# A change to a kernel

A Trainium2 kernel in raw Bass. Each change is traced through the code before it is run; then its result is given, and at the end why.

## The inputs

The reference program's inputs, by name, type and shape:

~~~text
L0_attn_x: float32 [16, 256, 128]
L0_attn_w_qkv: float32 [128, 384]
L0_attn_w_out: float32 [128, 128]
L0_attn_b_out: float32 [128]
L0_attn_proj: float32 [16, 8, 32]
L0_ffn_router_w: float32 [8, 128]
L0_ffn_router_b: float32 [8]
L0_ffn_temperature: float32 [1]
L0_ffn_wg: float32 [8, 128, 256]
L0_ffn_wp: float32 [8, 128, 256]
L0_ffn_wo: float32 [8, 256, 128]
~~~

## The kernel

This version passes the check below. Parts that the changes do not touch are left out, as marked.

~~~python
from contextlib import ExitStack
import concourse.bass as bass
from concourse import mybir
F32 = mybir.dt.float32
F32R = mybir.dt.float32r
I32 = mybir.dt.int32
ALU = mybir.AluOpType
ACT = mybir.ActivationFunctionType
AX_X = mybir.AxisListType.X
P = 128
LN_EPS = 1e-5
DEN_EPS = 1e-6
GATE_EPS = 1e-8
SINKHORN_ITERS = 3
SQRT_TABLE = "sqrt_and_others"
EXP_LN_TABLE = "natural_log_exp_and_others"
def build_program(nc, x, wqT, wkT, wv, w_out, b_out, proj, router_wT, router_b, temperature, w_expert, out):
    D = wv.shape[0]
    NT = x.shape[1] // D
    NB = NT // 2
    HEADS, F = 16, proj.shape[1]
    HD = D // HEADS
    E = router_wT.shape[1]
    FF = w_expert.shape[2] // 3
    FC = FF // P
    FEAT = HEADS * F
    CH = FEAT // P
    HC = HEADS // CH
    VC = HC * HD
    AUG = VC + HC
    TOPK = 2
    ST = 256
    SLOT_TILES = (NT * P * TOPK - E) // ST + E
    LOOP = 6
    GROUP = 4
    NG = NT // GROUP
    BY_ACT = 2
    LOOP_FROM = 2
    LINKS = 8
    EARLY = 14
    FLIGHT = 4
    PER_TWO = 10
    LEAD = 1
    YR = 16
    DX = D + 16
    USED = D + 2
    SPARE = SLOT_TILES * ST
    TOKENS = NT * P
    slots_x = nc.dram_tensor("slots_x", [SLOT_TILES * ST, DX], F32, kind="Internal").ap()
    rows_y = nc.dram_tensor("rows_y", [SLOT_TILES * ST + TOPK * TOKENS, D], F32, kind="Internal").ap()
    with ExitStack() as ctx:
        def sb(name, shape, dt=F32):
            return ctx.enter_context(nc.sbuf_tensor(name, shape, dt))
        def sem(name):
            return ctx.enter_context(nc.semaphore(name))
        ident = sb("ident", [P, P])
        ones = sb("ones", [P, P])
        earlier = sb("earlier", [P, P])
        earlier_r, ones_r = sb("earlier_r", [P, P], F32R), sb("ones_r", [P, P], F32R)
        head_of_row = sb("head_of_row", [P, HEADS])
# ... lines 61 to 66 left out
        gap = sb("gap", [P, 2 * SLOT_TILES])
        acc = sb("acc", [P, NT, D])
        xn = sb("xn", [P, NT, DX])
        v_aug = sb("v_aug", [P, NT, CH * AUG])
        wqT_sb, wkT_sb, wv_sb, w_out_sb = (sb(n, [P, D]) for n in ("wqT_sb", "wkT_sb", "wv_sb", "w_out_sb"))
# ... lines 72 to 95 left out
        W = NT * E
# ... lines 97 to 102 left out
        gate_sum, gate_inv, best_rank = (sb(n, [P, NT]) for n in ("gate_sum", "gate_inv", "best_rank"))
        top = [sb(f"top{k}", [P, NT]) for k in range(TOPK)]
        chosen = [sb(f"chosen{k}", [P, W]) for k in range(TOPK)]
        is_best, ranked = (sb(n, [P, W]) for n in ("is_best", "ranked"))
        mask = sb("mask", [P, W], F32R)
        top_sum, top_inv = sb("top_sum", [P, NT]), sb("top_inv", [P, NT])
        second_weight = sb("second_weight", [P, NT])
        prefix, start = (sb(n, [P, E, NT]) for n in ("prefix", "start"))
        position, picked = sb("position", [P, W]), [sb(f"picked{k}", [P, W]) for k in range(TOPK)]
# ... lines 112 to 128 left out
        bank = [ctx.enter_context(nc.psum_tensor(f"bank{i}", [P, 512], F32)) for i in range(8)]
        V_BANK, Z_BANK, QT_BANK, KV_BANK, ROUTE_BANK = 0, 1, 5, 6, 7
        ND = CH * AUG
# ... lines 132 to 140 left out
        xnT_ready, xnT_copied, scores_ready, base_added = (
            sem(n) for n in ("xnT_ready", "xnT_copied", "scores_ready", "base_added"))
# ... lines 143 to 150 left out
        attT_ready, attT_copied, proj_ready, acc_added = (
            sem(n) for n in ("attT_ready", "attT_copied", "proj_ready", "acc_added"))
# ... lines 153 to 161 left out
        scattered = [sem(f"scattered{i}") for i in range(FLIGHT)]
# ... lines 163 to 165 left out
        meta_set, weights_set, bias_added = sem("meta_set"), sem("weights_set"), sem("bias_added")
# ... lines 167 to 171 left out
        added_by_pool, added_by_dve = sem("added_by_pool"), sem("added_by_dve")
        out_stored = sem("out_stored")
        N_FEATURE_WEIGHTS, N_WEIGHTS = 3, 5
        def routing_tile(j):
            return (j % 2) * NB + j // 2
        def by_tile(t):
            return t[:, :].rearrange("p (i e) -> p i e", e=E)
        def by_expert(t):
            return t[:, :].rearrange("p (e i) -> p i e", e=E)
        def wide(t, n):
            return t[:, :].unsqueeze(2).broadcast_to([P, t.shape[1], n])
        def over_tiles(t, n):
            return t[:, :].unsqueeze(1).broadcast_to([P, n, t.shape[1]])
        def xnT(j):
            return v_aug[:, j, 0:P]
        def xnT_group(g):
            return v_aug[:, g * GROUP:(g + 1) * GROUP, 0:P]
        def v_group(g):
            return v_aug[:, g * GROUP:(g + 1) * GROUP, :].rearrange("p j (c a) -> p (j c) a", a=AUG)
        def by_token_tile(t):
            return t.rearrange("p (j d) -> p j d", d=P)
        def v_bank(g):
            return bank[(KV_BANK, V_BANK)[g % 2]]
        def qT_bank(h, route):
            return QT_BANK if h == 0 or route else ROUTE_BANK
        def late(v, n):
            return not isinstance(v, int) or v >= n
        def attend_early(engine, step, ahead_of_last=None):
            step(-1, -1, 1, back=False, tail=False, route=True)
            step(0, 0, 0, tail=False, route=True)
            for b in range(1, EARLY):
                if b == EARLY - 1 and ahead_of_last:
                    ahead_of_last()
                step(b, b // 2, b % 2)
        def attend_late(step):
            for b in range(EARLY, NB + 1):
                step(b, b // 2, b % 2, front=b + 1 < NB, back=b < NB)
        def ahead(n, q, r):
            return LOOP * q + r + n, q + (r + n) // LOOP, (r + n) % LOOP
        def y_tile(r, t):
            return xn[:, 2 * (r % YR) + t, 0:D]
        def y_plane(k, g):
            whole = (xn, w_tile)[k][:, :, :].rearrange("p j d -> p (j d)")
            return whole[:, g * GROUP * D:(g + 1) * GROUP * D]
        def in_token_order(t, col):
            return t[:, :, col].rearrange("p (n two) -> p two n", two=2)
        def in_routing_order(t):
            return t[:, :].rearrange("p (two n) -> p two n", two=2)
        def store_group(engine, g, added, before):
            engine.wait_ge(added, TOPK * (before + 1))
            cols = slice(g * GROUP * D, (g + 1) * GROUP * D)
            engine.dma_start(out[:, cols], acc[:, g * GROUP:(g + 1) * GROUP, :].rearrange("p j d -> p (j d)"))\
                .then_inc(out_stored, 16)
        def combine(engine, k, g, added, before):
            engine.wait_ge(plane_landed[k][g], 16)
            if k == 1:
                engine.wait_ge(added, TOPK * before + 1)
            tiles = acc[:, g * GROUP:(g + 1) * GROUP, :].rearrange("p j d -> p (j d)")
            engine.tensor_tensor(tiles, y_plane(k, g), tiles, ALU.add).then_inc(added, 1)
        def exists(k):
            return not isinstance(k, int) or k < SLOT_TILES
        def experts(engine, step):
            for k in range(LOOP):
                step(k // LOOP, k % LOOP)
            last = (SLOT_TILES - LOOP + 1) // LOOP
            with engine.Fori(1, last) as q:
                for r in range(LOOP):
                    step(q, r)
            for k in range(LOOP * last, SLOT_TILES):
                step(k // LOOP, k % LOOP)
        block = ctx.enter_context(nc.Block())
        @block.sync
        def _(sp):
            for g in range(NG):
                cols = slice(g * GROUP * D, (g + 1) * GROUP * D)
                sp.dma_start(acc[:, g * GROUP:(g + 1) * GROUP, :].rearrange("p j d -> p (j d)"),
                             x[:, cols]).then_inc(x_landed[g], 16)
            for dst, src in ((wv_sb[:, :], wv), (w_out_sb[:, :], w_out), (b_out_sb[:, :], b_out.broadcast_to([P, D])),
                             (router_b_sb[:, :], router_b.broadcast_to([P, E])),
                             (temp_sb[:, :], temperature.broadcast_to([P, 1]))):
                sp.dma_start(dst, src).then_inc(weights_landed, 16)
            sp.wait_ge(zeros_set, 1)
            ZR = ST * SLOT_TILES // P
            for r in range(0, ZR, 2):
                rows = slots_x.rearrange("(p r) d -> p (r d)", p=P)
                sp.dma_start(rows[:, r * DX:(r + 2) * DX], zeros).then_inc(zeros_landed, 16)
            expert_reg = sp.alloc_register("expert_reg")
            xs = slots_x.rearrange("(k t p) d -> k p t d", t=2, p=P)
            def load_rows(k, q, r):
                if late(k, LOOP):
                    sp.wait_ge(y_copied, k - LOOP + 1)
                sp.dma_start(x_tile[r][:, :, :],
                             xs[bass.ds(k, 1), :, :, 0:USED].rearrange("a p t d -> (a p) t d"))\
                    .then_inc(rows_landed[r], 16)
            def load_weights(k, q, r):
                sp.reg_load(expert_reg, expert_i[0:1, bass.ds(k, 1)])
                e = bass.ds(sp.snap(expert_reg, min_val=0, max_val=E - 1), 1)
                if late(k, LOOP):
                    sp.wait_ge(y_ready, k - LOOP + 1)
                sp.dma_start(w_tile[:, r, :], w_expert[e, :, :].rearrange("a p n -> (a p) n"))\
                    .then_inc(w_landed[r], 16)
            def expert_step(q, r):
                weights, rows = ahead(LOOP - 1, q, r), ahead(4, q, r)
                if exists(weights[0]) and late(weights[0], LOOP):
                    load_weights(*weights)
                if exists(rows[0]):
                    load_rows(*rows)
            sp.wait_ge(zeros_landed, 16 * (ST * SLOT_TILES // P // 2))
            sp.wait_ge(experts_ready, 1)
            for k in range(LOOP):
                load_weights(*ahead(k, 0, 0))
            for i in range(FLIGHT):
                sp.wait_ge(scattered[i], 16 * NT * TOPK // FLIGHT)
            for k in range(4):
                load_rows(*ahead(k, 0, 0))
            experts(sp, expert_step)
            for n in range(YR):
                r = (SLOT_TILES + n) % YR
                sp.wait_ge(y_sent[r], 2 * 16 * len(range(r, SLOT_TILES, YR)))
            planes = rows_y[SPARE:SPARE + TOPK * TOKENS, :].rearrange("(k p j) d -> k p (j d)", k=TOPK, p=P)
            for n in range(NG // 2):
                for g in (n, NG // 2 + n):
                    for k in range(TOPK):
                        sp.dma_start(y_plane(k, g), planes[k, :, g * GROUP * D:(g + 1) * GROUP * D])\
                            .then_inc(plane_landed[k][g], 16)
            for g in range(NG // 2):
                store_group(sp, g, added_by_pool, g)
            sp.wait_ge(out_stored, 16 * NG)
        @block.gpsimd
        def _(pool):
            def row_after(k):
                pool.iota(xn[:, :, D], pattern=[[1, NT]], base=SPARE + k * TOKENS, channel_multiplier=NT,
                          allow_small_or_imprecise_dtypes=True).then_inc(meta_set, 1)
            pool.memset(head_of_row[:, :], 1.0).then_inc(head_set, 1)
            pool.memset(eps_tile[:, :], LN_EPS).then_inc(consts_set, 1)
            pool.memset(ones[:, :], 1.0).then_inc(consts_set, 1)
            pool.wait_ge(head_set, 1)
            pool.affine_select(out=head_of_row[:, :], in_=head_of_row[:, :], compare_op=ALU.is_ge, fill=0.0, base=0,
                               pattern=[[-HD, HEADS]], channel_multiplier=1).then_inc(head_set, 1)
            pool.memset(zeros, 0.0).then_inc(zeros_set, 1)
            pool.wait_ge(head_set, 2)
            pool.affine_select(out=head_of_row[:, :], in_=head_of_row[:, :], compare_op=ALU.is_ge, fill=0.0,
                               base=HD - 1, pattern=[[HD, HEADS]], channel_multiplier=-1).then_inc(head_set, 1)
            pool.memset(ident[:, :], 0.0).then_inc(zeros_set, 1)
            pool.memset(xn[:, :, D:DX], 0.0).then_inc(zeros_set, 1)
            pool.memset(earlier[:, :], 1.0).then_inc(zeros_set, 1)
            pool.memset(scan_keep[:, :, :], 1.0).then_inc(zeros_set, 1)
            pool.wait_ge(zeros_set, 5)
            pool.affine_select(out=ident[:, :], in_=ident[:, :], compare_op=ALU.not_equal, fill=1.0, base=0,
                               pattern=[[-1, P]], channel_multiplier=1).then_inc(ident_set, 1)
            pool.affine_select(out=earlier[:, :], in_=earlier[:, :], compare_op=ALU.is_ge, fill=0.0, base=-1,
                               pattern=[[1, P]], channel_multiplier=-1).then_inc(consts_set, 1)
            pool.wait_ge(consts_set, 3)
            pool.tensor_copy(earlier_r[:, :], earlier[:, :]).then_inc(consts_set, 1)
            pool.tensor_copy(ones_r[:, :], ones[:, :]).then_inc(consts_set, 1)
            row_after(0)
            pool.iota(spare_row[:, :], pattern=[[P, 2 * SLOT_TILES]], base=0, channel_multiplier=1,
                      allow_small_or_imprecise_dtypes=True).then_inc(consts_set, 1)
            pool.memset(scan_keep[:, :, 0:1], 0.0).then_inc(consts_set, 1)
            pool.iota(rank_of_expert[:, :], pattern=[[-1, E]], base=E, channel_multiplier=0,
                      allow_small_or_imprecise_dtypes=True).then_inc(consts_set, 1)
            pool.iota(tile_number[:, :, :], pattern=[[ST, SLOT_TILES], [0, E]], base=0, channel_multiplier=0,
                      allow_small_or_imprecise_dtypes=True).then_inc(consts_set, 1)
            for g in range(NG):
                pool.wait_ge(rstd_done, g + 1)
                for t in range(GROUP - BY_ACT):
                    j = g * GROUP + t
                    ins = pool.tensor_scalar(xn[:, j, 0:D], acc[:, j, :], moments[:, j, 0:1], rstd[:, j:j + 1],
                                             ALU.subtract, ALU.mult)
                ins.then_inc(xn_by_pool, 1)
            for g in range(NG):
                cols = slice(g * GROUP * P, (g + 1) * GROUP * P)
                pool.wait_ge(xnT_copied, g + 1)
                pool.tensor_copy(by_token_tile(xnT_high[:, cols]), xnT_group(g)).then_inc(xnT_rounded, 1)
# ... lines 346 to 348 left out
                    .then_inc(xnT_split, 1)
            def set_ones(g):
                pool.wait_ge(v_ready, g + 1)
                pool.wait_ge(xnT_split, g + 1)
                pool.memset(v_group(g)[:, :, VC:AUG], 1.0).then_inc(ones_set, 1)
            def half_tile(n):
                return n // 2, slice(n % 2 * D // 2, (n % 2 + 1) * D // 2)
            def add_xn(n):
                j, cols = half_tile(n)
                pool.tensor_tensor(acc[:, j, cols], acc[:, j, cols], xn[:, j, cols], ALU.add).then_inc(base_added, 1)
            def add_bias(g):
                tiles = acc[:, g * GROUP:(g + 1) * GROUP, :]
                pool.tensor_tensor(tiles, tiles, over_tiles(b_out_sb, GROUP), ALU.add).then_inc(bias_added, 1)
            pool.wait_ge(weights_landed, 16 * N_WEIGHTS)
            pool.wait_ge(xn_by_pool, NG)
            pool.wait_ge(xn_by_act, NG)
            for g in range(NG - 2):
                set_ones(g)
                add_bias(g)
            pool.wait_ge(gates_exped, 1)
            parts = by_tile(gate_exp)
            for n in range(3):
                half, to = E >> (n + 1), (gate_half, gate_quarter, gate_sum)[n]
                if n >= 1:
                    pool.wait_ge(gates_summed, n)
                to = to[:, :].rearrange("p (i e) -> p i e", e=half)
                pool.tensor_tensor(to, parts[:, :, 0:half], parts[:, :, half:2 * half], ALU.add).then_inc(gates_summed, 1)
                parts = to
            pool.wait_ge(gates_summed, 3)
            pool.tensor_scalar(gate_sum[:, :], gate_sum[:, :], GATE_EPS, None, ALU.add).then_inc(gates_summed, 1)
            for g in range(NG - 2, NG):
                set_ones(g)
            pool.wait_ge(zeros_landed, 16 * (ST * SLOT_TILES // P // 2))
            pool.wait_ge(weights_set, TOPK)
            for k in range(TOPK):
                pool.wait_ge(slots_ready, k + 1)
                pool.wait_ge(bias_added, NG - 2)
                if k == 1:
                    pool.wait_ge(base_added, NT)
                    for i in range(FLIGHT):
                        pool.wait_ge(scattered[i], 16 * NT // FLIGHT)
                    for g in range(NG - 2, NG):
                        add_bias(g)
                    row_after(1)
                    pool.tensor_copy(in_token_order(xn, D + 1), in_routing_order(second_weight)).then_inc(meta_set, 1)
                    pool.wait_ge(meta_set, 3)
                for j in range(NT):
                    i = routing_tile(j)
                    n = k * NT + j
                    if n >= FLIGHT:
                        pool.wait_ge(scattered[n % FLIGHT], 16 * (n // FLIGHT))
                    pool.wait_ge(z_shifted, 4 * LOOP_FROM - LEAD + 8 * n // PER_TWO)
                    pool.indirect_dma_start(slots_x, bass.IndirectOffsetOnAxis(slot_i[k][:, i:i + 1], 0),
                                            xn[:, j, :], None).then_inc(scattered[n % FLIGHT], 16)
                    add_xn(n)
            def send_rows(k):
                pool.wait_ge(y_copied, k + 1)
                for t in range(2):
                    pool.indirect_dma_start(rows_y, bass.IndirectOffsetOnAxis(row_i[:, k, t:t + 1], 0), y_tile(k, t), None)\
                        .then_inc(y_sent[k % YR], 16)
                    pool.memset(gap[:, 2 * k + t:2 * k + t + 1], 0.0)
            pool.wait_ge(acc_added, EARLY - 1)
            for k in range(SLOT_TILES):
                send_rows(k)
            pool.wait_ge(acc_added, GROUP // 2 * (NG // 2))
            for n in range(NG // 2):
                for k in range(TOPK):
                    combine(pool, k, n, added_by_pool, n)
        CONSTS = 9
        @block.tensor
        def _(pe):
            def feature_weights():
                pe.wait_ge(diag_ready, 1)
                diag = proj_diag[:, :, :].rearrange("p h f -> p (h f)")
                pe.matmul(bank[2][:, :], wkT_sb[:, :], diag, start=True, stop=True).then_inc(w_feat_ready, 1)
                pe.matmul(bank[3][:, :], wqT_sb[:, :], diag, start=True, stop=True).then_inc(w_feat_ready, 1)
            def keep_warm(n, free_bank):
                for _ in range(n):
                    pe.matmul(bank[free_bank][:, 0:P], ones[:, :], ones[:, :], start=True, stop=True)
            def transposes(g):
                if g >= 2:
                    pe.wait_ge(xnT_copied, g - 1)
                pe.wait_ge(xn_by_pool, g + 1)
                pe.wait_ge(xn_by_act, g + 1)
                for t in range(GROUP):
                    mm = pe.transpose(bank[g % 2][:, t * P:(t + 1) * P], xn[:, g * GROUP + t, 0:D], ident[:, :])
                mm.then_inc(xnT_ready, 1)
            def router(g):
                pe.wait_ge(xnT_copied, g + 1)
                for t in range(GROUP):
                    j = g * GROUP + t
                    i = routing_tile(j)
                    mm = pe.matmul(bank[ROUTE_BANK][:, i * E:(i + 1) * E], xnT(j),
                                   router_sb[:, :], start=True, stop=True)
                mm.then_inc(scores_ready, 1)
            pe.wait_ge(consts_set, 2)
# ... lines 445 to 453 left out
            def xT(t, f, half):
                return t[:, (2 * f + half) * P:(2 * f + half + 1) * P]
            def z(n, f):
                if n == 0:
                    pe.wait_ge(xnT_split, f // 2 + 1)
                if late(f, 1):
                    pe.wait_ge(z_shifted, 4 * f + n - 3)
                to, half, qk = bank[Z_BANK + n][:, :], n % 2, n // 2
                pe.matmul(to, xT(xnT_high, f, half), w_feat_high[:, qk, :], start=True, stop=False)
                pe.matmul(to, xT(xnT_high, f, half), w_feat_low[:, qk, :], start=False, stop=False)
                pe.matmul(to, xT(xnT_low, f, half), w_feat_high[:, qk, :], start=False, stop=True).then_inc(z_ready, 1)
            def values(g):
                if g == 0:
# ... lines 467 to 469 left out
                for t in range(GROUP):
                    mm = pe.matmul(v_bank(g)[:, t * P:(t + 1) * P], xnT(g * GROUP + t), wv_sb[:, :], start=True, stop=True)
                mm.then_inc(v_ready, 1)
            def kv(b, par):
# ... lines 474 to 476 left out
                if late(b, 1):
                    pe.wait_ge(att_ready, b)
                if isinstance(b, int) and b == EARLY:
                    pe.wait_ge(y_copied, SLOT_TILES)
                for c in range(CH):
# ... lines 482 to 485 left out
            def qT(h, b, par, route):
                pe.wait_ge(feat_ready, 4 * b + 3 + h)
                if h == 1 and route:
                    pe.wait_ge(qT_copied, 2 * b + 1)
                elif h == 1:
                    pe.wait_ge(slots_ready, TOPK)
                    pe.wait_ge(qT_copied, 2 * b)
                elif late(b, 2):
                    pe.wait_ge(acc_added, b - 1)
                for c in range(CH):
                    mm = pe.transpose(bank[qT_bank(h, route)][:, c * P:(c + 1) * P],
                                      feat[par][2 + h][:, c * P:(c + 1) * P], ident[:, :])
                mm.then_inc(qT_ready, 1)
            def numden(b, par):
                pe.wait_ge(qT_copied, 2 * b + 2)
                pe.wait_ge(kv_masked, b + 1)
                for h in range(2):
                    for c in range(CH):
                        at = ND + (h * CH + c) * AUG
                        mm = pe.matmul(bank[KV_BANK][:, at:at + AUG], qT_sb[h][:, c * P:(c + 1) * P],
                                       kv_sb[par][:, c, :], start=True, stop=True)
                mm.then_inc(nd_ready, 1)
            def attention_T(b):
                pe.wait_ge(att_ready, b + 1)
                for h in range(2):
                    mm = pe.transpose(bank[V_BANK][:, (2 + h) * P:(3 + h) * P], att[:, h * P:(h + 1) * P],
                                      ident[:, :])
                mm.then_inc(attT_ready, 1)
            def project(b, last, route):
                pe.wait_ge(attT_copied, b + 1)
                if not last:
                    pe.wait_ge(qT_copied, 2 * b + (4 if route else 3))
                for h in range(2):
                    mm = pe.matmul(bank[QT_BANK][:, h * P:(h + 1) * P], attT[:, h * P:(h + 1) * P],
                                   w_out_sb[:, :], start=True, stop=True)
                mm.then_inc(proj_ready, 1)
            def route_link(n):
                part = n % 5
                if n < 0:
                    router(NG - 1)
                elif n >= 5 * SINKHORN_ITERS:
                    if n == 5 * SINKHORN_ITERS + 1:
                        pe.wait_ge(mask_ready, 1)
                        pe.matmul(bank[ROUTE_BANK][:, 0:W], earlier_r[:, :], mask[:, :], start=True, stop=True)
                        pe.matmul(bank[ROUTE_BANK][:, W:2 * W], ones_r[:, :], mask[:, :], start=True, stop=True)\
                            .then_inc(counts_ready, 1)
                elif part == 2:
                    values(2 * (n // 5))
                    pe.wait_ge(row_normed, n // 5 + 1)
                    for h in range(2):
                        mm = pe.transpose(bank[ROUTE_BANK][:, h * P:(h + 1) * P], row_log[:, h * P:(h + 1) * P],
                                          ident[:, :])
                    mm.then_inc(cols_in, 1)
                elif part == 4:
                    values(2 * (n // 5) + 1)
                    pe.wait_ge(col_normed, n // 5 + 1)
                    for h in range(2):
                        mm = pe.transpose(bank[ROUTE_BANK][:, W + h * P:W + (h + 1) * P],
                                          col_log[:, h * P:(h + 1) * P], ident[:, :])
                    mm.then_inc(rows_in, 1)
            def step(b, b_half, par, front=True, back=True, tail=True, route=False):
                f, f_par = b + 1, 1 - par
                link = LINKS * f if route else None
                if route and b < 0:
                    route_link(link - 1)
                if front:
                    z(0, f)
                elif back:
                    keep_warm(6, ROUTE_BANK)
                if route and b >= 0:
                    route_link(link - 1)
                if front:
                    z(1, f)
                if route:
                    for n in range(3):
                        route_link(link + n)
                    z(2, f)
                    route_link(link + 3)
                    route_link(link + 4)
                    z(3, f)
                    route_link(link + 5)
                    route_link(link + 6)
                if back:
                    if route:
                        values(NG - 2)
                        values(NG - 1)
                    kv(b, par)
                if tail:
                    attention_T(b - 1)
                if not front and back:
                    keep_warm(3, ROUTE_BANK)
                if back:
                    qT(0, b, par, route)
                if front and not route:
                    z(2, f)
                if back:
                    qT(1, b, par, route)
                if route and back:
                    route_link(link + LINKS)
                if front and not route:
                    z(3, f)
                if tail:
                    project(b - 1, last=not back, route=route)
                if not front and back:
                    keep_warm(3, Z_BANK)
                if back:
                    numden(b, par)
            pe.wait_ge(xnT_copied, NG)
            pe.wait_ge(w_feat_split, 2)
            attend_early(pe, step)
            def rows_T(k, q, r):
                pe.wait_ge(rows_landed[r], 16 * (q + 1))
                if late(k, 2):
                    pe.wait_ge(xT_low_ready, k - 1)
                for t in range(2):
                    mm = pe.transpose(bank[r % 2][:, t * P:(t + 1) * P], x_tile[r][:, t, 0:D], ident[:, :])
                mm.then_inc(xT_ready, 1)
            def up(k, q, r):
                par = r % 2
# ... lines 605 to 608 left out
                for half in range(2):
                    for c in range(FC):
                        cols = slice(half * FF + c * P, half * FF + (c + 1) * P)
                        to = bank[2 + 2 * half + par][:, c * ST:(c + 1) * ST]
                        pe.matmul(to, w_high[par][:, cols], xT_high[par][:, :], start=True, stop=False)
                        pe.matmul(to, w_high[par][:, cols], xT_low[par][:, :], start=False, stop=False)
                        mm = pe.matmul(to, w_low[par][:, cols], xT_high[par][:, :], start=False, stop=True)
                    mm.then_inc(up_ready, 1)
            def down(k, q, r):
# ... lines 618 to 626 left out
            def expert_step(q, r):
                if exists(ahead(2, q, r)[0]):
                    rows_T(*ahead(2, q, r))
                if exists(ahead(1, q, r)[0]):
                    up(*ahead(1, q, r))
                down(*ahead(0, q, r))
            pe.wait_ge(z_shifted, 4 * (EARLY + 1))
            pe.wait_ge(acc_added, EARLY - 1)
            keep_warm(6, 4)
            rows_T(0, 0, 0)
            rows_T(1, 0, 1)
            keep_warm(4, 4)
            up(0, 0, 0)
            pe.wait_ge(att_ready, EARLY)
            experts(pe, expert_step)
            attend_late(step)
        @block.scalar
        def _(act):
# ... lines 645 to 649 left out
            def root(g):
                act.wait_ge(moments_done, g + 1)
                tiles = slice(g * GROUP, (g + 1) * GROUP)
                act.activation(std[:, tiles], moments[:, tiles, 1], ACT.Sqrt, bias=eps_tile[:, :])\
                    .then_inc(std_done, 1)
            def normalise(g):
                act.wait_ge(shift_done, g + 1)
                for j in range((g + 1) * GROUP - BY_ACT, (g + 1) * GROUP):
                    ins = act.activation(xn[:, j, 0:D], acc[:, j, :], ACT.Identity, bias=shift[:, j:j + 1],
                                         scale=rstd[:, j:j + 1])
                ins.then_inc(xn_by_act, 1)
            def copy_xnT(g):
                act.wait_ge(xnT_ready, g + 1)
                act.copy(xnT_group(g), by_token_tile(bank[g % 2][:, :])).then_inc(xnT_copied, 1)
# ... lines 664 to 679 left out
            def copy_values(g):
                act.wait_ge(v_ready, g + 1)
                act.wait_ge(xnT_split, g + 1)
                act.copy(v_group(g)[:, :, 0:VC], v_bank(g)[:, :].rearrange("p (b v) -> p b v", v=VC)).then_inc(v_copied, 1)
            def copy_qT(h, b, route):
                act.wait_ge(qT_ready, 2 * b + h + 1)
                if late(b, 1):
                    act.wait_ge(nd_ready, b)
                act.copy(qT_sb[h][:, :], bank[qT_bank(h, route)][:, :]).then_inc(qT_copied, 1)
            def copy_attT(b):
                act.wait_ge(attT_ready, b + 1)
                if late(b, 1):
                    act.wait_ge(proj_ready, b)
                act.copy(attT[:, :], bank[V_BANK][:, 2 * P:4 * P]).then_inc(attT_copied, 1)
            def route_link(n):
                it, part = n // 5, n % 5
                if n == 5 * SINKHORN_ITERS:
                    act.wait_ge(rows_in, SINKHORN_ITERS)
                    act.activation(gate_exp[:, :], bank[ROUTE_BANK][:, W:2 * W], ACT.Exp).then_inc(gates_exped, 1)
                elif n < 5 * SINKHORN_ITERS:
                    if part == 0:
                        act.wait_ge(row_shifted, it + 1)
                        act.activation(row_exp[:, :], row_shift[:, :], ACT.Exp).then_inc(row_exped, 1)
                    elif part == 1:
                        act.wait_ge(row_summed, it + 1)
                        act.activation(row_ln[:, :], row_sum[:, :], ACT.Ln).then_inc(row_lned, 1)
                        copy_values(2 * it)
                    elif part == 3:
                        act.wait_ge(col_maxed, it + 1)
                        act.activation(col_exp[:, :], bank[ROUTE_BANK][:, 0:W], ACT.Exp, bias=col_negmax[:, :],
                                       accum_out=col_sum[:, :]).then_inc(col_summed, 1)
                        act.wait_ge(col_summed, it + 1)
                        act.activation(col_ln[:, :], col_sum[:, :], ACT.Ln).then_inc(col_lned, 1)
                        copy_values(2 * it + 1)
            def step(b, b_half, par, front=True, back=True, tail=True, route=False):
                f, f_par = b + 1, 1 - par
                link = LINKS * f if route else None
                def links(*slots):
                    for n in slots:
                        if route:
                            route_link(link + n)
                links(0)
                if front:
                    features(0, f, f_par)
                links(1, 2)
                if front:
                    features(1, f, f_par)
                links(3, 4)
                if route:
                    features(2, f, f_par)
                    links(5, 6, 7)
                if back and route:
                    copy_values(NG - 2)
                    copy_values(NG - 1)
# ... lines 734 to 737 left out
                if back:
                    copy_qT(1, b, route)
                if front and not route:
                    features(2, f, f_par)
                if front:
                    features(3, f, f_par)
            def rows_high(k, q, r):
                act.wait_ge(xT_ready, k + 1)
                if late(k, 2):
                    act.wait_ge(up_ready, 2 * k - 2)
                act.copy(xT_high[r % 2][:, :], bank[r % 2][:, 0:ST]).then_inc(xT_high_ready, 1)
            def weights_high(k, q, r):
                act.wait_ge(w_landed[r], 16 * (q + 1))
                act.copy(w_high[r % 2][:, :], w_tile[:, r, 0:2 * FF]).then_inc(w_high_ready, 1)
            def first_weights_high():
                for k in range(2):
                    weights_high(k, 0, k)
            def relu(k, q, r):
                act.wait_ge(up_ready, 2 * k + 1)
                if late(k, 2):
                    act.wait_ge(hidden_ready, k - 1)
                act.activation(gate_act[r % 2][:, :], bank[2 + r % 2][:, :], ACT.Relu).then_inc(relu_done, 1)
            def expert_step(q, r):
                if exists(ahead(2, q, r)[0]):
                    rows_high(*ahead(2, q, r))
                    weights_high(*ahead(2, q, r))
                if exists(ahead(1, q, r)[0]):
                    relu(*ahead(1, q, r))
            attend_early(act, step, first_weights_high)
            for k in range(2):
                rows_high(k, 0, k)
            relu(0, 0, 0)
            experts(act, expert_step)
            attend_late(step)
            for n in range(NG // 2):
                store_group(act, NG // 2 + n, added_by_dve, n)
        @block.vector
        def _(dve):
            dve.memset(chunk_mask[:, :], 0.0).then_inc(chunk_mask_set, 1)
            dve.wait_ge(chunk_mask_set, 1)
            for m in range(HC):
                rows = slice(F * m, F * (m + 1))
                dve.memset(chunk_mask[rows, HD * m:HD * (m + 1)], 1.0).then_inc(chunk_mask_set, 1)
                dve.memset(chunk_mask[rows, VC + m:VC + m + 1], 1.0).then_inc(chunk_mask_set, 1)
            def statistics(g):
                dve.wait_ge(x_landed[g], 16)
                for t in range(GROUP):
                    ins = dve.bn_stats(stats[:, g * GROUP + t, :], acc[:, g * GROUP + t, :])
                ins.then_inc(stats_done, 1)
                dve.wait_ge(stats_done, g + 1)
                for t in range(GROUP):
                    ins = dve.bn_aggr(moments[:, g * GROUP + t, :], stats[:, g * GROUP + t, :])
                ins.then_inc(moments_done, 1)
            def scale_and_shift(g):
                tiles = slice(g * GROUP, (g + 1) * GROUP)
                dve.wait_ge(std_done, g + 1)
                dve.reciprocal(rstd[:, tiles], std[:, tiles]).then_inc(rstd_done, 1)
                dve.wait_ge(rstd_done, g + 1)
                dve.scalar_tensor_tensor(shift[:, tiles], moments[:, tiles, 0], -1.0, rstd[:, tiles],
                                         ALU.mult, ALU.mult).then_inc(shift_done, 1)
# ... lines 798 to 814 left out
            def args(n):
                return bank[Z_BANK + n][:, :].rearrange("p (h f) -> p h f", f=F)
            def z_max(n, f):
                dve.wait_ge(z_ready, 4 * f + n + 1)
                dve.tensor_reduce(neg_max[n][:, :], args(n), AX_X, ALU.max, negate=True).then_inc(z_negmax, 1)
            def z_shift(n, f):
                dve.wait_ge(z_negmax, 4 * f + n + 1)
                if late(f, 1):
                    dve.wait_ge(feat_ready, 4 * f + n - 3)
                dve.tensor_tensor(z_sb[n][:, :].rearrange("p (h f) -> p h f", f=F), args(n), wide(neg_max[n], F),
                                  ALU.add).then_inc(z_shifted, 1)
            def mask_kv(b, par):
                dve.wait_ge(kv_ready, b + 1)
                if late(b, 2):
                    dve.wait_ge(nd_ready, b - 1)
                dve.tensor_tensor(kv_sb[par][:, :, :], bank[KV_BANK][:, 0:CH * AUG].rearrange("p (c a) -> p c a", c=CH),
                                  over_tiles(chunk_mask, CH), ALU.mult).then_inc(kv_masked, 1)
            nd = bank[KV_BANK][:, ND:ND + 2 * CH * AUG].rearrange("p (c a) -> p c a", a=AUG)
            def denominators(b):
                dve.wait_ge(nd_ready, b + 1)
                dve.tensor_scalar(den[:, :, :], nd[:, :, VC:AUG], DEN_EPS, None, ALU.add).then_inc(den_step, 1)
            def invert(b):
                dve.wait_ge(den_step, 2 * b + 1)
                dve.reciprocal(inv_den[:, :, :], den[:, :, :]).then_inc(den_step, 1)
            def divide(b):
                dve.wait_ge(den_step, 2 * b + 2)
                if late(b, 1):
                    dve.wait_ge(attT_ready, b)
                dve.tensor_tensor(att[:, :].rearrange("p (c m d) -> p c m d", c=2 * CH, m=HC),
                                  nd[:, :, 0:VC].rearrange("p c (m d) -> p c m d", m=HC),
                                  inv_den[:, :, :].unsqueeze(3).broadcast_to([P, 2 * CH, HC, HD]), ALU.mult)\
                    .then_inc(att_ready, 1)
            def add_projection(b):
                dve.wait_ge(proj_ready, b + 1)
                dve.wait_ge(base_added, 4 * b + 4)
                if b == GROUP // 2 * (NG - 2):
                    dve.wait_ge(bias_added, NG)
                tiles = acc[:, bass.ds(2 * b, 2), :]
                dve.tensor_tensor(tiles, bank[QT_BANK][:, 0:2 * P].rearrange("p (t d) -> p t d", t=2), tiles, ALU.add)\
                    .then_inc(acc_added, 1)
            own = [0]
            def settle(ins):
                own[0] += 1
                ins.then_inc(route_step, 1)
                dve.wait_ge(route_step, own[0])
            def choose(k, values):
                settle(dve.tensor_reduce(top[k][:, :], by_tile(values), AX_X, ALU.max))
                settle(dve.tensor_tensor(by_tile(is_best), by_tile(values), wide(top[k], E), ALU.is_equal))
                settle(dve.tensor_tensor(by_tile(ranked), by_tile(is_best), over_tiles(rank_of_expert, NT), ALU.mult))
                settle(dve.tensor_reduce(best_rank[:, :], by_tile(ranked), AX_X, ALU.max))
                settle(dve.tensor_tensor(by_tile(chosen[k]), by_tile(ranked), wide(best_rank, E), ALU.is_equal))
            def route_link(n):
                it, part = n // 5, n % 5
                if n < 5 * SINKHORN_ITERS:
                    if part == 0:
                        if it == 0:
                            dve.wait_ge(scores_ready, NG)
                            settle(dve.scalar_tensor_tensor(
                                by_tile(scores), bank[ROUTE_BANK][:, 0:W].rearrange("p (i e) -> p i e", e=E),
                                inv_temp[:, :], over_tiles(router_b_sb, NT), ALU.mult, ALU.add))
                            src = scores[:, :]
                        else:
                            dve.wait_ge(rows_in, it)
                            src = bank[ROUTE_BANK][:, W:2 * W]
                        src = src.rearrange("p (i e) -> p i e", e=E)
                        settle(dve.tensor_reduce(row_max[:, :], src, AX_X, ALU.max))
                        dve.tensor_tensor(by_tile(row_shift), src, wide(row_max, E), ALU.subtract)\
                            .then_inc(row_shifted, 1)
                    elif part == 1:
                        dve.wait_ge(row_exped, it + 1)
                        dve.tensor_reduce(row_sum[:, :], by_tile(row_exp), AX_X, ALU.add).then_inc(row_summed, 1)
                    elif part == 2:
                        dve.wait_ge(row_lned, it + 1)
                        dve.tensor_tensor(by_tile(row_log), by_tile(row_shift), wide(row_ln, E), ALU.subtract)\
                            .then_inc(row_normed, 1)
                    elif part == 3:
                        dve.wait_ge(cols_in, it + 1)
                        dve.tensor_reduce(col_negmax[:, :], bank[ROUTE_BANK][:, 0:W], AX_X, ALU.max, negate=True)\
                            .then_inc(col_maxed, 1)
                    elif part == 4:
                        dve.wait_ge(col_lned, it + 1)
                        dve.tensor_scalar(col_log[:, :], bank[ROUTE_BANK][:, 0:W], col_negmax[:, :], col_ln[:, :],
                                          ALU.add, ALU.subtract).then_inc(col_normed, 1)
                elif n == 5 * SINKHORN_ITERS:
                    dve.wait_ge(gates_exped, 1)
                    choose(0, gate_exp)
                elif n == 5 * SINKHORN_ITERS + 1:
                    settle(dve.scalar_tensor_tensor(rest[:, :], chosen[0][:, :], -4.0, gate_exp[:, :], ALU.mult, ALU.add))
                    choose(1, rest)
                    dve.tensor_tensor(by_expert(mask), by_tile(chosen[0]), by_tile(chosen[1]), ALU.add).then_inc(mask_ready, 1)
                elif n == 5 * SINKHORN_ITERS + 2:
                    share()
                    place()
            def share():
                dve.wait_ge(gates_summed, 4)
                settle(dve.reciprocal(gate_inv[:, :], gate_sum[:, :]))
                for k in range(TOPK):
                    settle(dve.tensor_tensor(top[k][:, :], top[k][:, :], gate_inv[:, :], ALU.mult))
                settle(dve.scalar_tensor_tensor(top_sum[:, :], top[0][:, :], GATE_EPS, top[1][:, :], ALU.add, ALU.add))
                settle(dve.reciprocal(top_inv[:, :], top_sum[:, :]))
                dve.wait_ge(meta_set, 1)
                dve.tensor_tensor(in_token_order(xn, D + 1), in_routing_order(top[0]), in_routing_order(top_inv), ALU.mult)\
                    .then_inc(weights_set, 1)
                dve.tensor_tensor(second_weight[:, :], top[1][:, :], top_inv[:, :], ALU.mult).then_inc(weights_set, 1)
            def place():
                dve.wait_ge(counts_ready, 1)
# ... lines 921 to 937 left out
                dve.tensor_scalar(expert_i[:, :], expert_f[:, :], float(E - 1), None, ALU.min).then_inc(experts_ready, 1)
            def step(b, b_half, par, front=True, back=True, tail=True, route=False):
                f = b + 1
                link = LINKS * f if route else None
# ... lines 942 to 984 left out
                if tail:
                    add_projection(b - 1)
                if front and not route:
                    z_shift(3, f)
            dve.wait_ge(chunk_mask_set, 1 + 2 * HC)
# ... lines 990 to 994 left out
            def rows_low(k, q, r):
                dve.wait_ge(xT_high_ready, k + 1)
                dve.tensor_tensor(xT_low[r % 2][:, :], bank[r % 2][:, 0:ST], xT_high[r % 2][:, :].bitcast(F32),
                                  ALU.subtract).then_inc(xT_low_ready, 1)
# ... lines 999 to 1014 left out
            def weights_low(k, q, r):
                dve.wait_ge(w_high_ready, k + 1)
                if late(k, 2):
                    dve.wait_ge(up_ready, 2 * k - 2)
                dve.tensor_tensor(w_low[r % 2][:, :], w_tile[:, r, 0:2 * FF], w_high[r % 2][:, :].bitcast(F32),
                                  ALU.subtract).then_inc(w_low_ready, 1)
            def first_weights_low():
                for k in range(2):
                    weights_low(k, 0, k)
# ... lines 1024 to 1030 left out
            attend_early(dve, step, first_weights_low)
            denominators(EARLY - 1)
            invert(EARLY - 1)
            divide(EARLY - 1)
            for k in range(2):
                rows_low(k, 0, k)
            multiply(0, 0, 0)
            dve.wait_ge(base_added, 2 * NT)
            for k in range(SLOT_TILES):
                expert_step(k // LOOP, k % LOOP)
            def combine_group(n):
                dve.wait_ge(acc_added, GROUP // 2 * (NG // 2 + n + 1))
                for k in range(TOPK):
                    combine(dve, k, NG // 2 + n, added_by_dve, n)
            for b in range(EARLY, NB):
                step(b, b // 2, b % 2, front=b + 1 < NB)
            combine_group(0)
            denominators(NB - 1)
            invert(NB - 1)
            divide(NB - 1)
            combine_group(1)
            combine_group(2)
            add_projection(NB - 1)
            combine_group(3)
def kernel(L0_attn_x, L0_attn_w_qkv, L0_attn_w_out, L0_attn_b_out, L0_attn_proj, L0_ffn_router_w, L0_ffn_router_b,
           L0_ffn_temperature, L0_ffn_wg, L0_ffn_wp, L0_ffn_wo):
    import numpy as np
    import concourse.bacc as bacc
    from concourse.bass_utils import run_bass_kernel_spmd
    x = np.asarray(L0_attn_x)
    B, T, D = x.shape
    NT = B * T // P
    w_qkv = np.asarray(L0_attn_w_qkv)
    wg, wp, wo = (np.asarray(a) for a in (L0_ffn_wg, L0_ffn_wp, L0_ffn_wo))
    E, _, FF = wg.shape
    wo_rows = wo.reshape(E, FF // P, P, D).transpose(0, 2, 1, 3).reshape(E, P, FF // P * D)
    arrays = {
        "x_dram": x.reshape(NT, P, D).transpose(1, 0, 2).reshape(P, NT * D),
        "wqT_dram": w_qkv[:, 0:D].T,
        "wkT_dram": w_qkv[:, D:2 * D].T,
        "wv_dram": w_qkv[:, 2 * D:3 * D],
        "w_out_dram": np.asarray(L0_attn_w_out),
        "b_out_dram": np.asarray(L0_attn_b_out).reshape(1, D),
        "proj_dram": np.asarray(L0_attn_proj).reshape(D, -1),
        "router_wT_dram": np.asarray(L0_ffn_router_w).T,
        "router_b_dram": np.asarray(L0_ffn_router_b).reshape(1, E),
        "temperature_dram": np.asarray(L0_ffn_temperature).reshape(1, 1),
        "w_expert_dram": np.concatenate([wg, wp, wo_rows], axis=2),
    }
    arrays = {n: np.ascontiguousarray(a) for n, a in arrays.items()}
    nc = bacc.Bacc("TRN2", target_bir_lowering=False, num_devices=1)
    args = [nc.dram_tensor(n, a.shape, mybir.dt.from_np(a.dtype), kind="ExternalInput").ap() for n, a in arrays.items()]
    out = nc.dram_tensor("out_dram", (P, NT * D), F32, kind="ExternalOutput").ap()
    build_program(nc, *args, out)
    r = run_bass_kernel_spmd(nc, [arrays], core_ids=[0])
    got = np.asarray(r.results[0]["out_dram"])
    return got.reshape(P, NT, D).transpose(1, 0, 2).reshape(B, T, D)
~~~

## The check

Each version is built for the chip and then run in the instruction-level simulator with its race detector on. The run must end, and the outputs must be finite and agree with the reference within bounds. A version can fail by a data race, a semaphore race, a deadlock, NaN or inf, wrong values, a read of memory that it has not written, or a refusal by the build. The simulator fills memory that was never written with NaN and refuses most reads of bytes that still belong to an earlier tile. The race detector takes semaphore waits and drains, with what follows from them, as order. Queue order serves between TensorE's matmuls and transposes, except in the row-tile case below; on another engine it does not order a compute instruction's write after an earlier compute instruction's read, whatever the distance. It also counts as data races, when nothing orders them, two engines on one PSUM bank and 32-partition quadrant, reads included; two matmuls from different row tiles of one tiling mode into one bank and quadrant; and two Pool instructions in which different Q7 cores both read or both write the same 16 partitions, the cores being counted from each operand's start partition. A wait on an engine's compute instruction covers its earlier compute instructions. Most reads of SBUF or PSUM bytes last written under another tensor's name are refused, padding included.

## Change 1, to the kernel above

~~~diff
--- before.py
+++ after.py
@@ -39,6 +39,7 @@
     LINKS = 8
     EARLY = 14
     FLIGHT = 4
+    SETTLED = 24
     PER_TWO = 10
     LEAD = 1
     YR = 16
@@ -296,12 +297,20 @@
                             .then_inc(plane_landed[k][g], 16)
             for g in range(NG // 2):
                 store_group(sp, g, added_by_pool, g)
-            sp.wait_ge(out_stored, 16 * NG)
+            sp.wait_ge(out_stored, 16 * (NG + 1))
         @block.gpsimd
         def _(pool):
-            def row_after(k):
-                pool.iota(xn[:, :, D], pattern=[[1, NT]], base=SPARE + k * TOKENS, channel_multiplier=NT,
-                          allow_small_or_imprecise_dtypes=True).then_inc(meta_set, 1)
+            def row_after(k, first, end):
+                pool.iota(xn[:, first:end, D], pattern=[[1, end - first]], base=SPARE + k * TOKENS + first,
+                          channel_multiplier=NT, allow_small_or_imprecise_dtypes=True).then_inc(meta_set, 1)
+            def second_choice(first, end, part):
+                for i in range(FLIGHT):
+                    pool.wait_ge(scattered[i], 16 * (end // FLIGHT))
+                row_after(1, first, end)
+                halves = slice(first // 2, end // 2)
+                pool.tensor_copy(in_token_order(xn, D + 1)[:, :, halves], in_routing_order(second_weight)[:, :, halves])\
+                    .then_inc(meta_set, 1)
+                pool.wait_ge(meta_set, 3 + 2 * part)
             pool.memset(head_of_row[:, :], 1.0).then_inc(head_set, 1)
             pool.memset(eps_tile[:, :], LN_EPS).then_inc(consts_set, 1)
             pool.memset(ones[:, :], 1.0).then_inc(consts_set, 1)
@@ -324,7 +333,7 @@
             pool.wait_ge(consts_set, 3)
             pool.tensor_copy(earlier_r[:, :], earlier[:, :]).then_inc(consts_set, 1)
             pool.tensor_copy(ones_r[:, :], ones[:, :]).then_inc(consts_set, 1)
-            row_after(0)
+            row_after(0, 0, NT)
             pool.iota(spare_row[:, :], pattern=[[P, 2 * SLOT_TILES]], base=0, channel_multiplier=1,
                       allow_small_or_imprecise_dtypes=True).then_inc(consts_set, 1)
             pool.memset(scan_keep[:, :, 0:1], 0.0).then_inc(consts_set, 1)
@@ -364,7 +373,6 @@
             pool.wait_ge(xn_by_act, NG)
             for g in range(NG - 2):
                 set_ones(g)
-                add_bias(g)
             pool.wait_ge(gates_exped, 1)
             parts = by_tile(gate_exp)
             for n in range(3):
@@ -382,19 +390,13 @@
             pool.wait_ge(weights_set, TOPK)
             for k in range(TOPK):
                 pool.wait_ge(slots_ready, k + 1)
-                pool.wait_ge(bias_added, NG - 2)
-                if k == 1:
-                    pool.wait_ge(base_added, NT)
-                    for i in range(FLIGHT):
-                        pool.wait_ge(scattered[i], 16 * NT // FLIGHT)
-                    for g in range(NG - 2, NG):
-                        add_bias(g)
-                    row_after(1)
-                    pool.tensor_copy(in_token_order(xn, D + 1), in_routing_order(second_weight)).then_inc(meta_set, 1)
-                    pool.wait_ge(meta_set, 3)
                 for j in range(NT):
                     i = routing_tile(j)
                     n = k * NT + j
+                    if k == 1 and j == 0:
+                        second_choice(0, SETTLED, 0)
+                    if k == 1 and j == SETTLED:
+                        second_choice(SETTLED, NT, 1)
                     if n >= FLIGHT:
                         pool.wait_ge(scattered[n % FLIGHT], 16 * (n // FLIGHT))
                     pool.wait_ge(z_shifted, 4 * LOOP_FROM - LEAD + 8 * n // PER_TWO)
@@ -407,9 +409,14 @@
                     pool.indirect_dma_start(rows_y, bass.IndirectOffsetOnAxis(row_i[:, k, t:t + 1], 0), y_tile(k, t), None)\
                         .then_inc(y_sent[k % YR], 16)
                     pool.memset(gap[:, 2 * k + t:2 * k + t + 1], 0.0)
+            pool.wait_ge(base_added, 2 * NT)
+            for g in range(NG):
+                pool.wait_ge(acc_added, min(GROUP // 2 * (g + 1), EARLY - 1))
+                add_bias(g)
             pool.wait_ge(acc_added, EARLY - 1)
             for k in range(SLOT_TILES):
                 send_rows(k)
+            pool.wait_ge(bias_added, NG)
             pool.wait_ge(acc_added, GROUP // 2 * (NG // 2))
             for n in range(NG // 2):
                 for k in range(TOPK):
@@ -556,6 +563,9 @@
                     route_link(link - 1)
                 if front:
                     z(1, f)
+                if front and not route:
+                    z(2, f)
+                    z(3, f)
                 if route:
                     for n in range(3):
                         route_link(link + n)
@@ -576,14 +586,10 @@
                     keep_warm(3, ROUTE_BANK)
                 if back:
                     qT(0, b, par, route)
-                if front and not route:
-                    z(2, f)
                 if back:
                     qT(1, b, par, route)
                 if route and back:
                     route_link(link + LINKS)
-                if front and not route:
-                    z(3, f)
                 if tail:
                     project(b - 1, last=not back, route=route)
                 if not front and back:
@@ -769,8 +775,13 @@
             relu(0, 0, 0)
             experts(act, expert_step)
             attend_late(step)
-            for n in range(NG // 2):
+            for n in range(NG // 2 - 1):
                 store_group(act, NG // 2 + n, added_by_dve, n)
+            act.wait_ge(added_by_dve, TOPK * (NG // 2))
+            for b in range(NB - 2, NB):
+                act.wait_ge(acc_added, b + 1)
+                act.dma_start(out[:, 2 * b * D:2 * (b + 1) * D], acc[:, 2 * b:2 * b + 2, :].rearrange("p j d -> p (j d)"))\
+                    .then_inc(out_stored, 16)
         @block.vector
         def _(dve):
             dve.memset(chunk_mask[:, :], 0.0).then_inc(chunk_mask_set, 1)
@@ -847,7 +858,7 @@
             def add_projection(b):
                 dve.wait_ge(proj_ready, b + 1)
                 dve.wait_ge(base_added, 4 * b + 4)
-                if b == GROUP // 2 * (NG - 2):
+                if b == EARLY - 1:
                     dve.wait_ge(bias_added, NG)
                 tiles = acc[:, bass.ds(2 * b, 2), :]
                 dve.tensor_tensor(tiles, bank[QT_BANK][:, 0:2 * P].rearrange("p (t d) -> p t d", t=2), tiles, ALU.add)\
@@ -1050,8 +1061,11 @@
             divide(NB - 1)
             combine_group(1)
             combine_group(2)
+            dve.wait_ge(acc_added, NB - 1)
+            for k in range(TOPK):
+                combine(dve, k, NG - 1, added_by_dve, NG // 2 - 1)
+            dve.wait_ge(added_by_dve, TOPK * (NG // 2))
             add_projection(NB - 1)
-            combine_group(3)
 def kernel(L0_attn_x, L0_attn_w_qkv, L0_attn_w_out, L0_attn_b_out, L0_attn_proj, L0_ffn_router_w, L0_ffn_router_b,
            L0_ffn_temperature, L0_ffn_wg, L0_ffn_wp, L0_ffn_wo):
     import numpy as np
~~~

### Trace

1. Hunks in order.
- `SETTLED = 24`: a new constant.
- SP: the final wait goes to `16 * (NG + 1)` on `out_stored`.
- Pool: `row_after` takes a tile range; `second_choice` is new (`xn` columns D and D+1, `scattered`, `meta_set`); the setup call becomes `row_after(0, 0, NT)`.
- Pool: `add_bias` leaves the `set_ones` loop. The k == 1 block with its waits on `bias_added`, `base_added` and full `scattered` goes, and two `second_choice` calls come in.
- Pool: bias for all groups is added after the scatters, gated by `base_added` and `acc_added`; a `bias_added` wait precedes `combine`.
- PE: `z(2,f)` and `z(3,f)` move before `kv` (banks 3 and 4).
- ACT: three group stores, then two half-group stores.
- DVE: the bias wait moves to b == EARLY - 1; the last group is combined before `add_projection(NB - 1)`.

2. Sizes. `slice(n % 2 * D // 2, ...)` and `[P, D]` with identity P give D = 128. EARLY = 14 with the late range ending at NB fits NB = 16, so NT = 32 and NG = 8. E = 8 follows from three halvings of the gate sum. SLOT_TILES = (8192 - 8)//256 + 8 = 39.

3. Store count. SP stores groups 0 to 3, which is 4. ACT stores groups 4, 5 and 6, then tiles 28-29 and 30-31, which is 5. Nine stores of 16 make 144 = 16 * (8 + 1). The columns `2 * b * D` for b = 14 and 15 cover tiles 28 to 31 exactly.

4. Is `xn` metadata overwritten while a first-choice scatter still reads it? Scatter n waits `scattered[n % 4] >= 16 * (n // 4)` before issue, so each semaphore has one DMA in flight. At n = 32 the wait is 16 * 6 = 96 on all four, meaning n = 0..23 have landed. The count cannot be filled by a later DMA, because the seventh on each semaphore is issued only after 96. This meets the Trainium skill's DMA page, which asks for one semaphore per in-flight slot. `row_after(1, 0, 24)` writes tiles 0..23 only; the DMAs that may still be open, n = 28..31, read tiles 28..31.

5. Second part, at n = 56. The wait is 128 on each semaphore, so n = 0..31 are done. The writes touch tiles 24..31; open second-choice DMAs (up to n = 55) read tiles 0..23. Disjoint.

6. Values and counts of the split. The iota gives SPARE + TOKENS + first + t + NT*p, the old value at tile first + t. For the weights, `halves` is 0:12 and then 12:16 of the 16 pairs, so token tiles 2n + two run 0..23 and 24..31, and the routing side takes the same n. `meta_set` is 1 after setup, 3 after part 0, 5 after part 1, matching `3 + 2 * part`. Both writes are waited on before the next scatter reads them. `second_weight` and the earlier DVE write to column D+1 are covered by `weights_set, TOPK`, and DVE itself waited `meta_set, 1`, which orders the first iota.

7. Does `add_xn` lose an order it had through `bias_added`? It now reads `acc` as the x load left it. Pool waited `xn_by_pool, NG` and `xn_by_act, NG`, so both normalising reads are finished, and `rstd_done` covers the DVE statistics. No bias write precedes it any more, so the removed wait guarded nothing left here.

8. Late bias against projections. Pool waits `base_added, 64`, its own additions. Then g = 0 waits `acc_added` 2, g = 3 waits 8, g = 5 waits 12, g = 6 and 7 wait 13. Group 6 holds tiles 24..27, that is b = 12 and 13. Thirteen means b = 12 is written; b = 13 is held by `if b == EARLY - 1: dve.wait_ge(bias_added, NG)`. Group 7 is b = 14 and 15, later on the same DVE stream, so that wait covers them. No pair of read-modify-writes is left free.

9. Could that pair of waits close a cycle? `acc_added` 13 needs `add_projection(12)`, run as the tail of DVE step 13, still in `attend_early`, with `base_added` 52 and no bias wait. The Pool scatter gate at n = 63 is 7 + 504//10 = 57, under the 60 that early steps reach. At n = 51 it is 47. So Pool reaches the bias loop, finishes it, and enters `send_rows`; the DVE expert loop waits `base_added, 2 * NT` before that. b = 13 comes in the late step, after the experts. No cycle.

10. Combine on Pool, groups 0..3. `bias_added, NG` is waited, and `acc_added` 8 covers b = 0..7. The k == 1 half waits `TOPK * before + 1`. On DVE, groups 4..6 come after the `bias_added` wait of b = 13.

11. Last group on DVE. Late steps 14 and 15 perform projections 13 and 14, so `acc_added, 15` is reachable and orders the read of tiles 28, 29. `combine` with before = 3 waits 7 between planes, then 8 is waited, then projection 15 writes tiles 30, 31. ACT's store of b = 14 waits 8 and 15 and reads tiles 28, 29, disjoint from that write; b = 15 waits 16. SP queues the plane loads before its own stores, so `plane_landed` does not hang on projection 15.

12. PE move, early steps. `z(2,f)` waits `z_shifted` 4f - 1 and `z(3,f)` waits 4f, for example 7 and 8 at f = 2. The value 4f comes from `z_shift(3, f-1)`, in DVE step b - 1 (at b = 1, the route step 0). Printed DVE work there, `add_projection(b - 2)`, needs PE `project(b - 2)` of PE step b - 1. `denominators(13)` stands after `attend_early`, which suggests that step b handles b - 1. Nothing printed asks for PE step b. The order of `z_ready` increments is still n = 0, 1, 2, 3.

13. PE move, late step b = 14, f = 15. `kv` waited `y_copied, SLOT_TILES`, and the moved `z` now run before that. Bank 3 was last written by `up(37)` and read by `relu(37)`; bank 4 by `up(38)`, with its reader presumably `multiply(38)`. `down` and `multiply` are left out. Yet `down(37)` and `down(38)` must consume hidden values made from both, and they precede `attend_late` on PE, so their data waits would order those reads. `z(1, 15)` into bank 2 already rests on that chain with `relu(38)`. The rows banks are 0 and 1, so `y_copied` would guard the KV bank rather than 3 or 4.

14. Operands. The Pool additions touch SBUF only; the split copy is a 3-D strided AP; all start at partition 0, so each Q7 core stays on its own 16 partitions. `b_out_sb` is covered by `weights_landed`.

15. Weighing. No fault follows from the printed lines. The riskiest new access is the late bias read-modify-write of group 6 beside projections 12 and 13, closed by `pool.wait_ge(acc_added, min(...))` and `dve.wait_ge(bias_added, NG)`. What remains is the moved `z` on banks 3 and 4 after the experts, whose closing wait lies in left-out lines. The forecast is that the version passes.

Verdict before the run: it passes the check (chance of passing: 84 in 100).

### Result

The version passed the check.

## Why change 1 passed

A near version failed with a data race:

~~~text
RaceCondition: Single-core race (core 0)
READ(acc) without proper synchronization with prior op WRITE(acc) which is Pool instruction #201, but this READ is only synchronized with Pool instructions through #200.
Prior Instruction I-968 :  PL TensorTensor wait:S[acc_added]>=2 out=[dt.float32@acc_set:[[4096, 128], [1, 512]]] in=[dt.float32@acc_set:[[4096, 128], [1, 512]], dt.float32@b_out_sb_set:[[128, 128], [0, 4], [1, 128]]] op=AluOpType.add  update:S[bias_added]++1
[cut]
~~~

From that version to this one:

~~~diff
--- before.py
+++ after.py
@@ -417,4 +417,5 @@
             for k in range(SLOT_TILES):
                 send_rows(k)
+            pool.wait_ge(bias_added, NG)
             pool.wait_ge(acc_added, GROUP // 2 * (NG // 2))
             for n in range(NG // 2):
~~~

The weakest place is Pool's own read-modify-write of `acc`. The change moves `add_bias(g)` for every group behind the scatters, and `combine(pool, ...)` later reads groups 0 to 3 of the same tensor.

The obvious wait there, `acc_added` at `GROUP // 2 * (NG // 2)` = 8, does not imply the bias. Projections 0 to 7 need no bias, and DVE waits for it only at `b == EARLY - 1`, which is 13. `plane_landed` follows DMAs, not Pool's additions.

The line that orders them is `pool.wait_ge(bias_added, NG)`. The near version differs by that line alone. Its message names the group 0 bias: `wait:S[acc_added]>=2`, 512 elements, `update:S[bias_added]++1`. The reader is not printed; likely it is the first `combine` on Pool. "Through #200" fits `base_added, 2 * NT`, which ends at the last `add_xn`, just before the bias.

The rule comes from the check and the message: Pool program order does not order this read after the write. The Trainium skill's GPSIMD page states the narrower hazard, a different core's partitions; here both operands start at partition 0. Whether the near version would go wrong on a chip was not run. In the earlier kernel, `pool.wait_ge(bias_added, NG - 2)` in the scatter loop covered groups 0 to 5.

The trace in hindsight. The forecast was right. Step 10 decided it: "`bias_added, NG` is waited" closes the pair the near version exposed. It does not say that `acc_added` 8 alone would leave the bias unordered, and step 15 ranks the DVE-side pair higher. No step that the forecast rests on is found false; step 1 only misplaces the removed `pool.wait_ge(bias_added, NG - 2)`, which stood before `if k == 1:` and ran for both values of k.

Recounted: 39 slot tiles, 144 on `out_stored`, 96 and 128 on `scattered`, `meta_set` 1, 3 and 5, and gate 57 under 60 all hold.

Steps 9, 12 and 13 lean on left-out parts of `step`, `down` and `multiply`; step 12's "suggests" and step 13's "presumably" are guesses. The pass settles, for the simulator, the doubt over banks 3 and 4 and over a cycle through `bias_added`.

To carry over. When an in-place addition on Pool is moved later, check that a wait or an explicit drain that covers that addition stands before Pool's next read of the same bytes. A count reached by another engine serves only if that engine's waits already covered the addition.
